# A change to a kernel

A Trainium2 kernel in Tile. Each change is traced through the code before it is run; then its result is given, and at the end why.

## The inputs

The reference program's inputs, by name, type and shape:

~~~text
L0_attn_x: float32 [2, 1024, 512]
L0_attn_Wq: float32 [512, 512]
L0_attn_bq: float32 [512]
L0_attn_Bq: float32 [16, 512]
L0_attn_Aq: float32 [512, 16]
L0_attn_Wk: float32 [512, 512]
L0_attn_bk: float32 [512]
L0_attn_Bk: float32 [16, 512]
L0_attn_Ak: float32 [512, 16]
L0_attn_Wv: float32 [512, 512]
L0_attn_bv: float32 [512]
L0_attn_Bv: float32 [16, 512]
L0_attn_Av: float32 [512, 16]
L0_attn_Wo: float32 [512, 512]
L0_attn_bo: float32 [512]
L0_attn_Bo: float32 [16, 512]
L0_attn_Ao: float32 [512, 16]
L0_ffn_Wg: float32 [512, 8]
L0_ffn_W1: float32 [8, 512, 704]
L0_ffn_W3: float32 [8, 512, 704]
L0_ffn_W2: float32 [8, 704, 512]
L0_ffn_sw1: float32 [512, 704]
L0_ffn_sw3: float32 [512, 704]
L0_ffn_sw2: float32 [704, 512]
~~~

## The kernel

This version passes the check below. Parts that the changes do not touch are left out, as marked.

~~~python
# ... lines 1 to 4 stand in the diff
from concourse.masks import make_identity
from concourse._compat import with_exitstack
F32 = mybir.dt.float32
F32R = mybir.dt.float32r
I32 = mybir.dt.int32
AF = mybir.ActivationFunctionType
ALU = mybir.AluOpType
AX = mybir.AxisListType
PSUM = bass.MemoryType.PSUM
DRAM = bass.MemoryType.DRAM
P = 128
B, L, D = 2, 1024, 512
T = B * L
NH, HD = 16, 32
NG = 4
KC = D // P
R = 16
LORA = 0.5
# ... lines 23 to 30 stand in the diff
@with_exitstack
def kernel_body(
    ctx, tc, xT, x, wT, bqk, bvo, lB, lAT, wg, w13, w2, s13, s2, out
):
    nc = tc.nc
    pe, act, dve, pool, sp = nc.tensor, nc.scalar, nc.vector, nc.gpsimd, nc.sync
    def f(ap):
        return ap.bitcast(F32)
    const = ctx.enter_context(tc.tile_pool(name="const", bufs=1, side="left"))
# ... lines 40 to 45 stand in the diff
    pool.memset(ones32, 1.0)
# ... lines 47 to 54 stand in the diff
    Qs = [stk.tile([98, 4, 512], F32R, name=f"qs{i}") for i in range(3)]
    for k_ in Ks:
        pool.memset(f(k_[96:98, :, :]), -1.0)
    qk_d = {}
    for w in range(2):
        for b in range(B):
            for g in range(NG):
                for hl in range(2):
                    qk_d[w, b, g, hl] = dram.tile([P, L], F32, name=f"qkd{w}{b}{g}{hl}")
    v_d = [dram.tile([L, D], F32, name=f"vd{b}") for b in range(B)]
    def load_k(g):
        kt = Ks[g % 2]
        for blk, hl in ((0, 0), (1, 1), (2, 0)):
            sp.dma_start(
                out=f(kt[32 * blk : 32 * blk + 32]),
                in_=qk_d[1, g // NG, g % NG, hl].rearrange("(h p) t -> p h t", p=32),
            )
    def load_q(u):
        g, qb = u // 2, u % 2
        for blk, hl in ((0, 0), (1, 0), (2, 1)):
            sp.dma_start(
                out=f(Qs[u % 3][32 * blk : 32 * blk + 32]),
                in_=qk_d[0, g // NG, g % NG, hl].rearrange("(h p) t -> p h t", p=32)[
# ... lines 78 to 87 stand in the diff
        sp.dma_start(out=lA_sb, in_=lAT)
        wh = [wp.tile([P, KC, D], F32R, name=f"wh{i}") for i in range(3)] + [wo_h]
        wl = [wp.tile([P, KC, D], F32R, name=f"wl{i}") for i in range(3)] + [wo_l]
        bv_bc = wp.tile([P, D], F32, name="bv_bc")
# ... lines 92 to 98 stand in the diff
        def prep_w(i, raws):
            for k in range(KC):
                lp = ps.tile([P, D], F32, name=f"lp{i}{k}", tag="ps")
                pe.matmul(
                    lp, lB_sb[:, i, k * P : k * P + P], lA_sb[:, i, :], start=True, stop=True
                )
                dve.scalar_tensor_tensor(raws[k], lp, LORA, raws[k], ALU.mult, ALU.add)
                act.copy(wh[i][:, k, :], raws[k])
                dve.tensor_tensor(wl[i][:, k, :], raws[k], f(wh[i][:, k, :]), ALU.subtract)
# ... lines 108 to 114 stand in the diff
                act.copy(hi, raw)
                dve.tensor_tensor(lo, raw, f(hi), ALU.subtract)
                res.append((hi, lo))
            return res
        def proj_qk(tb, xs, w, g):
            b, c0 = tb // 2, (tb % 2) * 512
            o = ps.tile([P, 512], F32, name=f"o{tb}{w}{g}", tag="ps")
            n = 0
            for k in range(KC):
                hi, lo = xs[k]
                a = wh[w][:, k, g * P : g * P + P]
                c = wl[w][:, k, g * P : g * P + P]
# ... lines 127 to 132 stand in the diff
            act.activation(oh, o, AF.Identity, bias=bias)
            dve.scalar_tensor_tensor(ol, o, bias, f(oh), ALU.add, ALU.subtract)
            sp.dma_start(out=qk_d[w, b, g, 0][:, c0 : c0 + 512], in_=f(oh))
            sp.dma_start(out=qk_d[w, b, g, 1][:, c0 : c0 + 512], in_=f(ol))
        def proj_v(tb, xs, t4):
            o = ps.tile([P, 512], F32, name=f"v{tb}{t4}", tag="ps")
            n = 0
            for k in range(KC):
                hi, lo = (z[:, t4 * P : t4 * P + P] for z in xs[k])
# ... lines 142 to 151 stand in the diff
        xs = load_x(0)
# ... lines 153 to 160 stand in the diff
                prep_w(2, load_w(2))
            for t4 in range(4):
                proj_v(tb, xs, t4)
            if tb == 0:
                prep_w(3, load_w(3))
            if tb < 3:
                xs = load_x(tb + 1)
            if tb == 1:
                load_k(0)
                load_q(0)
# ... lines 171 to 245 stand in the diff
            for pr in range(2):
                sb = big.tile([P, 2, 512], F32, name=f"st{t}_{pr}", tag="st")
                for j in range(2):
                    h = pr * 2 + j
                    pe.matmul(
                        sb[:, j, :],
                        Ks[g % 2][:, h, kc * P : kc * P + P],
                        Qs[u % 3][:, h, :],
# ... lines 254 to 263 stand in the diff
            if kc == 0:
                avs[u] = avp.tile([P, 512], F32, name=f"av{u}", tag="av")
            for h in range(4):
                pe.matmul(
                    avs[u][32 * h : 32 * h + 32, :],
                    vts[g][:, kc, 32 * h : 32 * h + 32],
                    pts[t, h // 2][:, h % 2, :],
                    start=kc == 0,
                    stop=kc == 7,
# ... lines 273 to 287 stand in the diff
            parts.append(lambda h: accs[u, h // 2][:, h % 2, :])
            for i, pf in enumerate(parts):
                for h in range(4):
                    pe.matmul(
                        sm[32 * h : 32 * h + 32, :],
                        ones32,
                        pf(h),
                        start=i == 0,
                        stop=i == len(parts) - 1,
# ... lines 297 to 303 stand in the diff
            dve.tensor_tensor(at_l[:, g % NG, cs], avt, f(at_h[:, g % NG, cs]), ALU.subtract)
        def load_v(g):
            vts[g] = ap.tile([P, 8, P], F32, name=f"vt{g}", tag="vt", bufs=2)
            sp.dma_start(
                out=vts[g],
                in_=v_d[g // NG].rearrange("(c p) d -> p c d", p=P)[
                    :, :, (g % NG) * P : (g % NG) * P + P
                ],
            )
        def load_res(b):
            for i in range(8):
                r0 = b * L + i * P
                sp.dma_start(out=x1[b][:, i, 0:D], in_=x[r0 : r0 + P, :])
                pool.tensor_tensor(x1[b][:, i, 0:D], x1[b][:, i, 0:D], bo_bc, ALU.add)
        def oproj(b, i):
            o = one.tile([P, 512], F32, name=f"op{b}{i}", tag="one")
            n = 0
            for k in range(KC):
                hi = at_h[:, k, i * P : i * P + P]
                lo = at_l[:, k, i * P : i * P + P]
                for lhs, rhs in ((hi, wo_h), (lo, wo_h), (hi, wo_l)):
                    pe.matmul(o, lhs, rhs[:, k, :], start=n == 0, stop=n == 11)
                    n += 1
            row = x1[b][:, i, 0:D]
            dve.tensor_tensor(row, o, row, ALU.add)
# ... lines 329 to 336 stand in the diff
                if u >= 1 and u + 2 < NU:
                    load_q(u + 2)
                if u % 2 == 0 and 2 <= u and u // 2 + 1 < B * NG:
                    load_k(u // 2 + 1)
                if u % 2 == 0 and u // 2 + 1 < B * NG:
                    load_v(u // 2 + 1)
                if u % 8 == 5:
# ... lines 344 to 404 stand in the diff
        nw = 1 if c == 5 else 2
        for j in range(nw):
            n = 0
            for k in range(KC):
                ws = [wt[:, q, (k * nw + j) * P : (k * nw + j) * P + P] for q in range(2)]
                for lhs, rhs in ((ws[0], xt[0]), (ws[0], xt[1]), (ws[1], xt[0])):
                    pe.matmul(
                        hp[:, j * 256 : j * 256 + 256], lhs, rhs[:, k, :],
                        start=n == 0, stop=n == 11,
                    )
                    n += 1
        hs = fr.tile([P, 2, 256], F32R, name=f"hs{e}_{blk}_{c}", tag="hs", bufs=7)
        sl = fr.tile([P, 256], F32, name=f"sl{e}_{blk}_{c}", tag="sl", bufs=2)
        if c < 5:
            act.activation(sl, hp[:, 0:256], AF.Silu)
            dve.tensor_tensor(sl, hp[:, 256:512], sl, ALU.mult)
            act.copy(hs[:, 0, :], sl)
            dve.tensor_tensor(hs[:, 1, :], sl, f(hs[:, 0, :]), ALU.subtract)
        else:
            act.activation(sl[64:128], hp[0:64, 0:256], AF.Silu)
            dve.tensor_tensor(sl[64:128], hp[64:128, 0:256], sl[64:128], ALU.mult)
            act.copy(hs[0:64, 0, :], sl[64:128])
            act.copy(hs[64:128, 1, :], sl[64:128])
            dve.tensor_tensor(
                hs[64:128, 0, :], sl[64:128], f(hs[64:128, 1, :]), ALU.subtract
            )
        return hs
    def ffn2(e, blk, hss, half):
        o = bank(f"y{e}_{blk}_{half}", "y", 2)
        cs = slice(half * P, half * P + P)
        n = 0
        for c in range(6):
            hs, wt = hss[c], wchunk[e, 6 + c]
            if c < 5:
                mm = (
                    (hs[:, 0, cs], wt[:, 0, :]),
                    (hs[:, 1, cs], wt[:, 0, :]),
                    (hs[:, 0, cs], wt[:, 1, :]),
                )
            else:
                mm = ((hs[:, 0, cs], wt[:, 0, :]), (hs[0:64, 0, cs], wt[0:64, 1, :]))
            for lhs, rhs in mm:
# ... lines 447 to 506 stand in the diff
        def t2(nm):
            return fl.tile([P, NT], F32, name=nm)
        def t1(nm):
            return fl.tile([P, E], F32, name=nm)
        def bc(a):
            return a.rearrange("p (t o) -> p t o", o=1).to_broadcast([P, NT, E])
        tt = dve.tensor_tensor
        mx, sm, gate = t2("mx"), t2("rsum"), t2("gate")
        dve.tensor_reduce(mx, lg, AX.X, ALU.max)
        ex = t3("ex")
        tt(ex, lg, bc(mx), ALU.subtract)
        act.activation(ex, ex, AF.Exp)
        dve.tensor_reduce(sm, ex, AX.X, ALU.add)
        dve.reciprocal(gate, sm)
        oh, fv = t3("oh"), t2("fv")
        tt(oh, lg, bc(mx), ALU.is_equal)
        tt(oh, oh, efirst, ALU.mult)
# ... lines 524 to 529 stand in the diff
            pe.matmul(pt_[:, : n * w], onesq, src, start=True, stop=True)
            a = fl.tile([P, n, w], F32, name=f"sca{nm}")
            c = fl.tile([P, n, w], F32, name=f"scb{nm}")
            dve.tensor_copy(a, pt_[:, : n * w].rearrange("p (t e) -> p t e", e=w))
            sh = 1
            while sh < n:
                dve.tensor_copy(c[:, :sh, :], a[:, :sh, :])
                tt(c[:, sh:, :], a[:, sh:, :], a[:, : n - sh, :], ALU.add)
                a, c = c, a
                sh *= 2
            piv = pi[:, : n * w].rearrange("p (t e) -> p t e", e=w)
            dve.tensor_copy(dst[:, 0:1, :], piv[:, 0:1, :])
# ... lines 542 to 548 stand in the diff
        dve.tensor_scalar(keep, ps1, float(CAP), None, ALU.is_le)
        tt(oh, oh, erow, ALU.mult)
        dve.tensor_reduce(flat, oh, AX.X, ALU.add)
        tt(flat, flat, ps1, ALU.add)
        for b in range(B):
            tt(
                x1[b][:, :, D : D + 1],
                gate[:, b * 8 : b * 8 + 8].rearrange("p (t o) -> p t o", o=1),
                keep[:, b * 8 : b * 8 + 8].rearrange("p (t o) -> p t o", o=1),
                ALU.mult,
# ... lines 559 to 565 stand in the diff
        dve.tensor_scalar(filled, tot[:, NT - 1, :], float(CAP), None, ALU.min)
        ca, cb = t1("ca"), t1("cb")
        dve.memset(ca[:, 0:1], 0.0)
        dve.tensor_scalar(ca[:, 1:], filled[:, : E - 1], -1.0, float(CAP), ALU.mult, ALU.add)
        sh = 1
        while sh < E:
            dve.tensor_copy(cb[:, :sh], ca[:, :sh])
            tt(cb[:, sh:], ca[:, sh:], ca[:, : E - sh], ALU.add)
# ... lines 574 to 576 left out
        tt(
            ge, bc(rank),
            ca.rearrange("p (o e) -> p o e", o=1).to_broadcast([P, NT, E]), ALU.is_gt,
        )
        tt(
            ge, ge,
            filled.rearrange("p (o e) -> p o e", o=1).to_broadcast([P, NT, E]), ALU.mult,
        )
        ds_ = t2("dslot")
        dve.tensor_reduce(ds_, ge, AX.X, ALU.add)
        tt(ds_, ds_, rank, ALU.add)
        tt(flat, flat, ds_, ALU.subtract)
        tt(flat, flat, keep, ALU.mult)
        tt(flat, flat, ds_, ALU.add)
        dve.tensor_scalar(slot_i, flat, -1.0, None, ALU.add)
        for i in range(NT):
            pool.indirect_dma_start(
                out=xd_d,
                out_offset=bass.IndirectOffsetOnAxis(ap=slot_i[:, i : i + 1], axis=0),
# ... lines 596 to 682 stand in the diff
    import concourse.bacc as bacc
    from concourse.bass_utils import run_bass_kernel_spmd
    g = lambda n: np.asarray(inputs[n])
    a = lambda n: g("L0_attn_" + n)
    m = lambda n: g("L0_ffn_" + n)
    def pack13(w1, w3):
        w1 = w1.reshape(KC, P, H).transpose(1, 0, 2)
        w3 = w3.reshape(KC, P, H).transpose(1, 0, 2)
        cs = []
        for c in range(6):
            s = slice(c * P, min(c * P + P, H))
            cs.append(np.concatenate([w1[:, :, s], w3[:, :, s]], axis=2).reshape(P, -1))
        return np.concatenate(cs, axis=1)
    def pack2(w):
        cs = [w[c * P : c * P + P] for c in range(5)]
        cs.append(np.concatenate([w[640:], w[640:]], axis=0))
        return np.concatenate(cs, axis=1)
    x = a("x").reshape(T, D)
    arrays = {
        "xT": x.reshape(4, 512, KC, P).transpose(0, 2, 3, 1),
        "x": x,
        "wT": np.stack([a("W" + n).T.reshape(KC, P, D) for n in "qkvo"]),
# ... lines 705 to 729 left out
~~~

## The check

Each version is built for the chip and then run in the instruction-level simulator with its race detector on. The run must end, and the outputs must be finite and agree with the reference within bounds. A version can fail by a data race, a semaphore race, a deadlock, NaN or inf, wrong values, a read of memory that it has not written, or a refusal by the build. The simulator fills memory that was never written with NaN and refuses most reads of bytes that still belong to an earlier tile. Tile gives a tile its slot at its first write; tiles of one tag take their slots in the order in which the code first writes them, while other ready work may be reordered; a deadlock over slots is found when the kernel is built. The race detector takes semaphore waits and drains, with what follows from them, as order. Queue order serves between TensorE's matmuls and transposes, except in the row-tile case below; on another engine it does not order a compute instruction's write after an earlier compute instruction's read, whatever the distance. It also counts as data races, when nothing orders them, two engines on one PSUM bank and 32-partition quadrant, reads included; two matmuls from different row tiles of one tiling mode into one bank and quadrant; and two Pool instructions in which different Q7 cores both read or both write the same 16 partitions, the cores being counted from each operand's start partition. A wait on an engine's compute instruction covers its earlier compute instructions. Most reads of SBUF or PSUM bytes last written under another tensor's name are refused, padding included.

## Change 1, to the kernel above

~~~diff
--- before.py
+++ after.py
@@ -1,4 +1,5 @@
 from contextlib import ExitStack
+from itertools import cycle
 import concourse.bass as bass
 import concourse.tile as tile
 from concourse import mybir
@@ -23,8 +24,21 @@
 SCALE = HD ** -0.5
 E, CAP, H = 8, 256, 704
 EPS = 1e-5
+RSEED = 0x5F3759DF - 0x400000 + 0x40000000
 NT = T // P
 LEAD = 11
+PTB = 11
+MAN1 = {mybir.EngineType.PE}
+MAN3 = {mybir.EngineType.PE}
+DIRECT = (3, 7)
+FIN = 1
+NRM = 7
+XTB = 5
+RB = 2
+BTB = 4
+AHEAD = 5
+W2_AT = {2: (0, 1), 3: (2,), 4: (3,), 5: (4, 5)}
+MPJ, MPP = 0, 3
 W13 = 5 * 1024 + 512
 W2W = 6 * 512
 XW = D + 2
@@ -40,6 +54,8 @@
     dram = ctx.enter_context(tc.tile_pool(name="dram", bufs=1, space=DRAM))
     x1p0 = ctx.enter_context(tc.tile_pool(name="x1p0", bufs=1, side="left"))
     x1a = x1p0.tile([P, 8, XW], F32, name="x1a")
+    x1p1 = ctx.enter_context(tc.tile_pool(name="x1p1", bufs=1, side="right"))
+    x1b = x1p1.tile([P, 8, XW], F32, name="x1b")
     ident = const.tile([P, P], F32, name="ident")
     make_identity(nc, ident)
     ones32 = const.tile([P, 32], F32, name="ones32")
@@ -47,8 +63,12 @@
     bqk_sb = const.tile([P, 8], F32, name="bqk_sb")
     bo_bc = const.tile([P, D], F32, name="bo_bc")
     att_left = ExitStack()
-    wop = att_left.enter_context(tc.tile_pool(name="wop", bufs=1, side="left"))
     stk = att_left.enter_context(tc.tile_pool(name="stk", bufs=1, side="left"))
+    mp_ = att_left.enter_context(tc.tile_pool(name="mp_", bufs=2, side="left"))
+    att_right = ExitStack()
+    wop = att_right.enter_context(tc.tile_pool(name="wop", bufs=1, side="right"))
+    one_ps = ExitStack()
+    one = one_ps.enter_context(tc.tile_pool(name="one", bufs=3, space=PSUM))
     wo_h = wop.tile([P, KC, D], F32R, name="wo_h")
     wo_l = wop.tile([P, KC, D], F32R, name="wo_l")
     Ks = [stk.tile([98, 4, 1024], F32R, name=f"ks{i}") for i in range(2)]
@@ -78,10 +98,55 @@
                     :, :, qb * 512 : qb * 512 + 512
                 ],
             )
-    with ExitStack() as ph1:
+    NU = B * NG * 2
+    mts, pts, avs, accs, vts = {}, {}, {}, {}, {}
+    def s1_step(s, part=None):
+        u, j = s // 8, s % 8
+        g = u // 2
+        if j == 0 and part in (None, 0):
+            mts[u] = mp_.tile([P, 32], F32, name=f"mt{u}", tag="mt", bufs=2)
+        h = j // 2
+        for qt in (2 * (j % 2), 2 * (j % 2) + 1):
+            for kh in range(2):
+                if part not in (None, 2 * (qt % 2) + kh):
+                    continue
+                s1 = one.tile([P, 512], F32, name=f"s1_{u}_{h}_{qt}_{kh}", tag="one")
+                pe.matmul(
+                    s1,
+                    Qs[u % 3][0:96, h, qt * P : qt * P + P],
+                    Ks[g % 2][0:96, h, kh * 512 : kh * 512 + 512],
+                    start=True,
+                    stop=True,
+                )
+                c = (h * 4 + qt) * 2 + kh
+                dve.tensor_reduce(mts[u][:, c : c + 1], s1, AX.X, ALU.max)
+        if j == MPJ and part in (None, MPP) and u:
+            finish_max(u - 1)
+    def finish_max(u):
+        m2 = mp_.tile([P, 16], F32, name=f"m2_{u}", tag="m2", bufs=2)
+        dve.tensor_reduce(
+            m2, mts[u].rearrange("p (a b) -> p a b", b=2), AX.X, ALU.max
+        )
+        mp = one.tile([P, 512], F32, name=f"mp{u}", tag="one")
+        pe.transpose(mp[0:16, 0:P], m2, ident)
+        mh = mp_.tile([16, P], F32R, name=f"mh{u}", tag="mh", bufs=2)
+        ml = mp_.tile([16, P], F32R, name=f"ml{u}", tag="ml", bufs=2)
+        act.copy(mh, mp[0:16, 0:P])
+        dve.tensor_tensor(ml, mp[0:16, 0:P], f(mh), ALU.subtract)
+        for i, m_ in enumerate((mh, ml)):
+            sp.dma_start(
+                out=f(Qs[u % 3][96 + i : 97 + i, :, :]).rearrange(
+                    "o h (q t) -> o (h q) t", t=P
+                ),
+                in_=f(m_),
+            )
+    with ExitStack() as ph1, tc.manual_schedule(engines=MAN1):
         wp = ph1.enter_context(tc.tile_pool(name="wp", bufs=1, side="right"))
         sg = ph1.enter_context(tc.tile_pool(name="sg", bufs=2, side="right"))
-        ps = ph1.enter_context(tc.tile_pool(name="ps1", bufs=6, space=PSUM))
+        ps = ph1.enter_context(tc.tile_pool(name="ps1", bufs=5, space=PSUM))
+        wraw_s = cycle([x1b[:, i, 0:D] for i in range(8)])
+        xraw_s = cycle([x1a[:, i, 0:D] for i in range(4)])
+        vv_s = cycle([x1a[:, i, 0:D] for i in range(4, 8)])
         lB_sb = wp.tile([R, 4, D], F32, name="lB_sb")
         lA_sb = wp.tile([R, 4, D], F32, name="lA_sb")
         sp.dma_start(out=lB_sb, in_=lB)
@@ -92,7 +157,7 @@
         def load_w(i):
             raws = []
             for k in range(KC):
-                raw = sg.tile([P, D], F32, name=f"wraw{i}{k}", tag="wraw", bufs=4)
+                raw = next(wraw_s)
                 sp.dma_start(out=raw, in_=wT[i, k])
                 raws.append(raw)
             return raws
@@ -108,7 +173,7 @@
         def load_x(tb):
             res = []
             for k in range(KC):
-                raw = sg.tile([P, 512], F32, name=f"xraw{tb}{k}", tag="xraw", bufs=3)
+                raw = next(xraw_s)
                 sp.dma_start(out=raw, in_=xT[tb, k])
                 hi = sg.tile([P, 512], F32R, name=f"xh{tb}{k}", tag="xh", bufs=6)
                 lo = sg.tile([P, 512], F32R, name=f"xl{tb}{k}", tag="xl", bufs=6)
@@ -127,6 +192,8 @@
                 for lhs, rhs in ((a, hi), (a, lo), (c, hi)):
                     pe.matmul(o, lhs, rhs, start=n == 0, stop=n == 11)
                     n += 1
+                    if n % 6 == 0:
+                        pre_s1(tb)
             bias = bqk_sb[:, w * 4 + g : w * 4 + g + 1]
             oh = sg.tile([P, 512], F32R, name=f"oh{tb}{w}{g}", tag="oh")
             ol = sg.tile([P, 512], F32R, name=f"ol{tb}{w}{g}", tag="ol")
@@ -142,10 +209,19 @@
                 for lhs, rhs in ((hi, wh[2]), (lo, wh[2]), (hi, wl[2])):
                     pe.matmul(o, lhs, rhs[:, k, :], start=n == 0, stop=n == 11)
                     n += 1
-            vv = sg.tile([P, 512], F32, name=f"vv{tb}{t4}", tag="vv")
+                    if n % 6 == 0:
+                        pre_s1(tb)
+            vv = next(vv_s)
             dve.tensor_tensor(vv, o, bv_bc, ALU.add)
             r0 = (tb % 2) * 512 + t4 * P
             sp.dma_start(out=v_d[tb // 2][r0 : r0 + P, :], in_=vv)
+        pre = iter(range(2 * LEAD))
+        def pre_s1(tb):
+            if tb == 3:
+                for i in pre:
+                    for part in (2 * (i % 2), 2 * (i % 2) + 1):
+                        s1_step(i // 2, part)
+                    break
         r0 = load_w(0)
         sp.dma_start(out=bqk_sb, in_=bqk)
         prep_w(0, r0)
@@ -153,8 +229,8 @@
         prep_w(1, load_w(1))
         for tb in range(4):
             for g in range(NG):
-                proj_qk(tb, xs, 0, g)
-                proj_qk(tb, xs, 1, g)
+                for w in range(2):
+                    proj_qk(tb, xs, w, g)
             if tb == 0:
                 sp.dma_start(out=bv_bc, in_=bvo[0:1, :].partition_broadcast(P))
                 sp.dma_start(out=bo_bc, in_=bvo[1:2, :].partition_broadcast(P))
@@ -171,75 +247,145 @@
                 load_q(1)
                 load_k(1)
                 load_q(2)
-    x1p1 = ctx.enter_context(
-        tc.tile_pool(name="x1p1", bufs=1, side="right", reuse_waits="tile")
-    )
-    x1b = x1p1.tile([P, 8, XW], F32, name="x1b")
+    po, rt, xts = {}, {}, {}
+    NB = T // 256
+    def p3(nm, side):
+        return ctx.enter_context(tc.tile_pool(name=nm, bufs=1, side=side, reuse_waits="tile"))
+    def bank(nm, tag, bufs):
+        if po["ps"] is one:
+            tag, bufs = "one", 3
+        return po["ps"].tile([P, 512], F32, name=nm, tag=tag, bufs=bufs)
+    def new_xt(nm):
+        return (
+            po['flx'].tile([P, KC, 256], F32R, name=f"xth{nm}", tag="xth", bufs=XTB),
+            po['flx'].tile([P, KC, 256], F32R, name=f"xtl{nm}", tag="xtl", bufs=XTB),
+        )
+    def xpose(xt, half, row, nm):
+        tp = bank(f"tp{nm}_{half}", "tp", 2)
+        for k in range(KC):
+            pe.transpose(tp[:, k * P : k * P + P], row[:, k * P : k * P + P], ident)
+        cs = slice(half * P, half * P + P)
+        tv = tp.rearrange("p (k t) -> p k t", k=KC)
+        act.copy(xt[0][:, :, cs], tv)
+        dve.tensor_tensor(xt[1][:, :, cs], tv, f(xt[0][:, :, cs]), ALU.subtract)
+    def router_setup():
+        fl = po["fl"]
+        wgf = fl.tile([P, KC, E], F32, name="wgf")
+        sp.dma_start(out=wgf, in_=wg)
+        wgr = fl.tile([P, KC, 2, 2 * E], F32R, name="wgr")
+        pool.memset(f(wgr), 0.0)
+        act.copy(wgr[:, :, 0, 0:E], wgf)
+        dve.tensor_tensor(wgr[:, :, 0, E : 2 * E], wgf, f(wgr[:, :, 0, 0:E]), ALU.subtract)
+        act.copy(wgr[:, :, 1, 0:E], wgf)
+        fold = fl.tile([2 * E, E], F32, name="fold")
+        pool.memset(fold, 0.0)
+        for base in (0, -E):
+            pool.affine_select(
+                out=fold, in_=fold, compare_op=ALU.not_equal, fill=1.0,
+                base=base, pattern=[[-1, E]], channel_multiplier=1,
+            )
+        upper = fl.tile([P, P], F32, name="upper")
+        pool.memset(upper, 1.0)
+        pool.affine_select(
+            out=upper, in_=upper, compare_op=ALU.is_ge, fill=0.0,
+            base=0, pattern=[[1, P]], channel_multiplier=-1,
+        )
+        onesq = fl.tile([P, P], F32, name="onesq")
+        pool.memset(onesq, 1.0)
+        tokid = fl.tile([P, NT], I32, name="tokid")
+        pool.iota(tokid, pattern=[[P, NT]], base=0, channel_multiplier=1)
+        for b in range(B):
+            pool.tensor_copy(
+                x1[b][:, :, D + 1 : D + 2].bitcast(I32),
+                tokid[:, b * 8 : b * 8 + 8].rearrange("p (t o) -> p t o", o=1),
+            )
+        erow = fl.tile([P, NT, E], F32, name="erow")
+        efirst = fl.tile([P, NT, E], F32, name="efirst")
+        for e in range(E):
+            pool.memset(erow[:, :, e : e + 1], float(CAP * e))
+            pool.memset(efirst[:, :, e : e + 1], float(E - e))
+        lg = fl.tile([P, NT, E], F32, name="lg")
+        rt.update(wgr=wgr, fold=fold, upper=upper, onesq=onesq, erow=erow, efirst=efirst, lg=lg)
+    lss = {}
+    def logits_a(blk):
+        xt = xts[blk]
+        lp = bank(f"lg{blk}", "tp", 2)
+        n = 0
+        for k in range(KC):
+            for q in range(2):
+                pe.matmul(
+                    lp[0 : 2 * E, 0:256], rt["wgr"][:, k, q, :], xt[q][:, k, :],
+                    start=n == 0, stop=n == 7,
+                )
+                n += 1
+        lss[blk] = po["fl"].tile([2 * E, 256], F32, name=f"ls{blk}", tag="ls", bufs=2)
+        act.copy(lss[blk], lp[0 : 2 * E, 0:256])
+    def logits_b(blk):
+        lt = bank(f"lt{blk}", "tp", 2)
+        for hf in range(2):
+            pe.matmul(
+                lt[:, hf * E : hf * E + E], lss[blk][:, hf * P : hf * P + P], rt["fold"],
+                start=True, stop=True,
+            )
+        dve.tensor_copy(
+            rt["lg"][:, 2 * blk : 2 * blk + 2, :],
+            lt[:, 0 : 2 * E].rearrange("p (t e) -> p t e", e=E),
+        )
+    def prep_block(blk):
+        xts[blk] = new_xt(f"s{blk}")
+        for hf in range(2):
+            i = blk * 2 + hf
+            xpose(xts[blk], hf, x1[i // 8][:, i % 8, 0:D], f"s{blk}")
+    wchunk, wraw = {}, {}
+    def w13_load(e, c):
+        w = 512 if c == 5 else 1024
+        if e < 0:
+            raw = po["frw"].tile([P, 2, 512], F32, name=f"w13r{c}", tag="w13r", bufs=RB)
+        else:
+            n = (e * 6 + c) % 7
+            raw = x1[n // 4][:, n % 4 * 2 : n % 4 * 2 + 2, 0:D]
+        raw = raw[:, : w // 512, :]
+        src = s13 if e < 0 else w13[e]
+        sp.dma_start(
+            out=raw, in_=src[:, c * 1024 : c * 1024 + w].rearrange("p (a b) -> p a b", b=512)
+        )
+        wraw[e, c] = raw
+    def w13_split(e, c):
+        raw = wraw[e, c]
+        hl = po["frw"].tile([P, 2, 2, 512], F32R, name=f"w13s{e}_{c}", tag="w13s", bufs=6)
+        hi, lo = (hl[:, q, : raw.shape[1], :] for q in range(2))
+        act.copy(hi, raw)
+        dve.tensor_tensor(lo, raw, f(hi), ALU.subtract)
+        wchunk[e, c] = hl.rearrange("p q a b -> p q (a b)")
     x1 = (x1a, x1b)
     def layer_norm(dst, src, small, nm):
-        st = small.tile([P, 6], F32, name=f"st{nm}", tag="lnst")
-        mv = small.tile([P, 2], F32, name=f"mv{nm}", tag="lnmv")
-        sc = small.tile([P, 4], F32, name=f"sc{nm}", tag="lnsc")
+        st = small.tile([P, 6], F32, name=f"st{nm}", tag="lnst", bufs=2)
+        mv = small.tile([P, 2], F32, name=f"mv{nm}", tag="lnmv", bufs=2)
+        sc = small.tile([P, 4], F32, name=f"sc{nm}", tag="lnsc", bufs=2)
         dve.bn_stats(st, src)
         dve.bn_aggr(mv, st)
-        v, hv, rs, q = (sc[:, i : i + 1] for i in range(4))
-        dve.tensor_scalar(v, mv[:, 1:2], EPS, None, ALU.add)
-        dve.tensor_scalar(hv, v, -0.5, None, ALU.mult)
-        dve.tensor_scalar(q.bitcast(I32), v.bitcast(I32), 1, None, ALU.logical_shift_right)
+        hv, rs, q = (sc[:, i : i + 1] for i in range(3))
+        dve.tensor_scalar(hv, mv[:, 1:2], -0.5, -0.5 * EPS, ALU.mult, ALU.add)
+        dve.tensor_scalar(q.bitcast(I32), hv.bitcast(I32), 1, None, ALU.logical_shift_right)
         dve.tensor_scalar(
-            rs.bitcast(I32), q.bitcast(I32), -1.0, float(0x5F3759DF), ALU.mult, ALU.add
+            rs.bitcast(I32), q.bitcast(I32), -1.0, float(RSEED), ALU.mult, ALU.add
         )
         for _ in range(3):
             dve.scalar_tensor_tensor(q, rs, hv, rs, ALU.mult, ALU.mult)
             dve.scalar_tensor_tensor(rs, q, 1.5, rs, ALU.add, ALU.mult)
         dve.tensor_scalar(dst, src, mv[:, 0:1], rs, ALU.subtract, ALU.mult)
-    with ExitStack() as ph2:
+    ph2 = ExitStack()
+    with ph2, tc.manual_schedule(engines={mybir.EngineType.PE}):
+        ptp = att_left.enter_context(
+            tc.tile_pool(name="ptp", bufs=PTB, side="left", reuse_waits="tile")
+        )
         ap = ph2.enter_context(
             tc.tile_pool(name="ap", bufs=1, side="right", reuse_waits="tile")
         )
         big = ph2.enter_context(tc.tile_pool(name="big", bufs=2, space=PSUM, reuse_waits="tile"))
-        one = ph2.enter_context(tc.tile_pool(name="one", bufs=3, space=PSUM, reuse_waits="tile"))
         avp = ph2.enter_context(tc.tile_pool(name="avp", bufs=1, space=PSUM, reuse_waits="tile"))
         at_h = ap.tile([P, NG, L], F32R, name="at_h")
         at_l = ap.tile([P, NG, L], F32R, name="at_l")
-        NU = B * NG * 2
-        mts, pts, avs, accs, vts = {}, {}, {}, {}, {}
-        def s1_step(s):
-            u, j = s // 8, s % 8
-            g = u // 2
-            if j == 0:
-                mts[u] = ap.tile([P, 32], F32, name=f"mt{u}", tag="mt", bufs=2)
-            h = j // 2
-            for qt in (2 * (j % 2), 2 * (j % 2) + 1):
-                for kh in range(2):
-                    s1 = one.tile([P, 512], F32, name=f"s1_{u}_{h}_{qt}_{kh}", tag="one")
-                    pe.matmul(
-                        s1,
-                        Qs[u % 3][0:96, h, qt * P : qt * P + P],
-                        Ks[g % 2][0:96, h, kh * 512 : kh * 512 + 512],
-                        start=True,
-                        stop=True,
-                    )
-                    c = (h * 4 + qt) * 2 + kh
-                    dve.tensor_reduce(mts[u][:, c : c + 1], s1, AX.X, ALU.max)
-            if j == 7:
-                m2 = ap.tile([P, 16], F32, name=f"m2_{u}", tag="m2", bufs=2)
-                dve.tensor_reduce(
-                    m2, mts[u].rearrange("p (a b) -> p a b", b=2), AX.X, ALU.max
-                )
-                mp = one.tile([P, 512], F32, name=f"mp{u}", tag="one")
-                pe.transpose(mp[0:16, 0:P], m2, ident)
-                mh = ap.tile([16, P], F32R, name=f"mh{u}", tag="mh", bufs=2)
-                ml = ap.tile([16, P], F32R, name=f"ml{u}", tag="ml", bufs=2)
-                act.copy(mh, mp[0:16, 0:P])
-                dve.tensor_tensor(ml, mp[0:16, 0:P], f(mh), ALU.subtract)
-                for i, m_ in enumerate((mh, ml)):
-                    sp.dma_start(
-                        out=f(Qs[u % 3][96 + i : 97 + i, :, :]).rearrange(
-                            "o h (q t) -> o (h q) t", t=P
-                        ),
-                        in_=f(m_),
-                    )
         def st_step(t):
             u, kc = t // 8, t % 8
             g = u // 2
@@ -254,10 +400,13 @@
                         start=True,
                         stop=True,
                     )
-                pt = ap.tile([P, 2, 512], F32, name=f"pt{t}_{pr}", tag="pt", bufs=7)
+                pt = ptp.tile([P, 2, 512], F32, name=f"pt{t}_{pr}", tag="pt")
                 act.activation(pt, sb, AF.Exp, scale=SCALE)
                 pts[t, pr] = pt
-        DIRECT = (3, 7)
+                if t + LEAD < NS:
+                    s1_step(t + LEAD, pr)
+                elif t + LEAD == NS and pr:
+                    finish_max(NU - 1)
         def av_step(t):
             u, kc = t // 8, t % 8
             g = u // 2
@@ -273,15 +422,14 @@
                     skip_group_check=True,
                 )
             for pr in range(2):
-                if kc == 1:
-                    acc = ap.tile([P, 2, 512], F32, name=f"acc{u}_{pr}", tag="acc", bufs=3)
-                    pool.tensor_tensor(acc, pts[t - 1, pr], pts[t, pr], ALU.add)
-                    accs[u, pr] = acc
-                elif kc > 1 and kc not in DIRECT:
-                    pool.tensor_tensor(accs[u, pr], accs[u, pr], pts[t, pr], ALU.add)
+                if kc == 0:
+                    accs[u, pr] = pts[t, pr]
+                elif kc not in DIRECT:
+                    eng = dve if u == NU - 1 else pool
+                    eng.tensor_tensor(accs[u, pr], accs[u, pr], pts[t, pr], ALU.add)
+        fin = {}
         def finish(u):
-            g, qb = u // 2, u % 2
-            avt = ap.tile([P, 512], F32, name=f"avt{u}", tag="avt", bufs=1)
+            avt = ap.tile([P, 512], F32, name=f"avt{u}", tag="avt", bufs=2)
             act.copy(avt, avs[u])
             sm = one.tile([P, 512], F32, name=f"sm{u}", tag="one")
             parts = [lambda h, k_=k_: pts[u * 8 + k_, h // 2][:, h % 2, :] for k_ in DIRECT]
@@ -297,7 +445,24 @@
                         skip_group_check=True,
                     )
             rc = ap.tile([P, 512], F32, name=f"rc{u}", tag="rc", bufs=1)
-            dve.reciprocal(rc, sm)
+            act.copy(rc, sm)
+            sd = dram.tile([4, 512], F32, name=f"sd{u}")
+            rd = dram.tile([4, 512], F32, name=f"rd{u}")
+            sp.dma_start(out=sd, in_=rc[0:P:32, :])
+            r16 = ap.tile([P, 16], F32, name=f"r16_{u}", tag="r16", bufs=1)
+            sp.dma_start(out=r16, in_=sd.rearrange("h (j c) -> (h j) c", c=16))
+            dve.reciprocal(r16, r16)
+            sp.dma_start(out=rd.rearrange("h (j c) -> (h j) c", c=16), in_=r16)
+            rc = ap.tile([P, 512], F32, name=f"rb{u}", tag="rb", bufs=1)
+            for h in range(4):
+                sp.dma_start(
+                    out=rc[32 * h : 32 * h + 32, :],
+                    in_=rd[h : h + 1, :].partition_broadcast(32),
+                )
+            fin[u] = (avt, rc)
+        def normalize(u):
+            g, qb = u // 2, u % 2
+            avt, rc = fin[u]
             dve.tensor_tensor(avt, avt, rc, ALU.mult)
             cs = slice(qb * 512, qb * 512 + 512)
             act.copy(at_h[:, g % NG, cs], avt)
@@ -329,8 +494,6 @@
             layer_norm(row, row, ap, f"a{b}{i}")
         NS = NU * 8
         load_v(0)
-        for s in range(LEAD):
-            s1_step(s)
         for t in range(NS):
             u, k = t // 8, t % 8
             if k == 0:
@@ -344,61 +507,67 @@
                     load_res(u // 8)
             st_step(t)
             if t + LEAD < NS:
-                s1_step(t + LEAD)
+                s1_step(t + LEAD, 2)
             if t:
                 av_step(t - 1)
-            if k == 2 and u:
+            if t + LEAD < NS:
+                s1_step(t + LEAD, 3)
+            if k == FIN and u:
                 finish(u - 1)
-            if k >= 3 and u in (8, 9):
-                i = (u - 8) * 4 + k - 3
-                if k < 7:
-                    oproj(0, i)
-            if k >= 4 and u == NU - 1:
-                oproj(1, k - 4)
+            if k == NRM and u:
+                normalize(u - 1)
+            if u in (9, 10) and k < 4:
+                oproj(0, (u - 9) * 4 + k)
         av_step(NS - 1)
+        for i in range(4):
+            oproj(1, i)
         finish(NU - 1)
+        att_left.close()
+        po.update(frw=p3("frw", "left"), flx=p3("flx", "left"), fl=p3("fl", "left"), ps=one)
+        router_setup()
+        for c in range(6):
+            w13_load(-1, c)
+        for c in range(2):
+            w13_split(-1, c)
+        for blk in range(4):
+            prep_block(blk)
+            if blk:
+                logits_a(blk - 1)
+                if blk > 1:
+                    logits_b(blk - 2)
+        normalize(NU - 1)
         for i in range(4, 8):
+            w13_split(-1, i - 2)
             oproj(1, i)
-    att_left.close()
+            if i == 4:
+                logits_a(3)
+                logits_b(2)
+        logits_b(3)
+    att_right.close()
+    one_ps.close()
+    fr = p3("fr", "right")
+    ps = ctx.enter_context(tc.tile_pool(name="ps3", bufs=1, space=PSUM, reuse_waits="tile"))
+    po["ps"] = ps
+    fl = po["fl"]
+    lg, upper, onesq, erow, efirst = (rt[n] for n in ("lg", "upper", "onesq", "erow", "efirst"))
+    slot_i = fl.tile([P, NT], I32, name="slot_i")
     xd_d = dram.tile([T, XW], F32, name="xd_d")
     bs_d = dram.tile([T, D], F32, name="bs_d")
-    fl = ctx.enter_context(tc.tile_pool(name="fl", bufs=1, side="left", reuse_waits="tile"))
-    fr = ctx.enter_context(tc.tile_pool(name="fr", bufs=1, side="right", reuse_waits="tile"))
-    ps = ctx.enter_context(tc.tile_pool(name="ps3", bufs=1, space=PSUM, reuse_waits="tile"))
-    def bank(nm, tag, bufs):
-        return ps.tile([P, 512], F32, name=nm, tag=tag, bufs=bufs)
-    slot_i = fl.tile([P, NT], I32, name="slot_i")
-    wchunk = {}
-    def w13_chunk(e, c):
-        w = 512 if c == 5 else 1024
-        src = s13 if e < 0 else w13[e]
-        raw = fr.tile([P, 1024], F32, name=f"w13r{e}_{c}", tag="w13r", bufs=2)
-        sp.dma_start(out=raw[:, :w], in_=src[:, c * 1024 : c * 1024 + w])
-        hl = fr.tile([P, 2, 1024], F32R, name=f"w13s{e}_{c}", tag="w13s", bufs=6)
-        act.copy(hl[:, 0, :w], raw[:, :w])
-        dve.tensor_tensor(hl[:, 1, :w], raw[:, :w], f(hl[:, 0, :w]), ALU.subtract)
-        wchunk[e, c] = hl
-    def w2_chunk(e, c):
+    ctx.enter_context(tc.manual_schedule(engines=MAN3))
+    def w2_load(e, c):
+        if e < 0:
+            raw = fr.tile([P, 512], F32, name=f"w2r{c}", tag="bt", bufs=BTB)
+        else:
+            raw = fr.tile([P, 512], F32, name=f"w2r{e}_{c}", tag="w2r", bufs=4)
         src = s2 if e < 0 else w2[e]
-        raw = fr.tile([P, 512], F32, name=f"w2r{e}_{c}", tag="w2r", bufs=2)
         sp.dma_start(out=raw, in_=src[:, c * 512 : c * 512 + 512])
+        wraw[e, 6 + c] = raw
+    def w2_split(e, c):
+        raw = wraw[e, 6 + c]
         hl = fr.tile([P, 2, 512], F32R, name=f"w2s{e}_{c}", tag="w2s", bufs=6)
         act.copy(hl[:, 0, :], raw)
         pool.tensor_tensor(hl[:, 1, :], raw, f(hl[:, 0, :]), ALU.subtract)
         wchunk[e, 6 + c] = hl
-    def new_xt(nm):
-        return (
-            fl.tile([P, KC, 256], F32R, name=f"xth{nm}", tag="xth", bufs=6),
-            fl.tile([P, KC, 256], F32R, name=f"xtl{nm}", tag="xtl", bufs=6),
-        )
-    def xpose(xt, half, row, nm):
-        tp = bank(f"tp{nm}_{half}", "tp", 2)
-        for k in range(KC):
-            pe.transpose(tp[:, k * P : k * P + P], row[:, k * P : k * P + P], ident)
-        cs = slice(half * P, half * P + P)
-        tv = tp.rearrange("p (k t) -> p k t", k=KC)
-        act.copy(xt[0][:, :, cs], tv)
-        dve.tensor_tensor(xt[1][:, :, cs], tv, f(xt[0][:, :, cs]), ALU.subtract)
     def ffn1(e, blk, xt, c):
         hp = bank(f"h{e}_{blk}_{c}", "hp", 3)
         wt = wchunk[e, c]
@@ -447,60 +616,6 @@
                 pe.matmul(o, lhs, rhs, start=n == 0, stop=n == 16)
                 n += 1
         return o
-    wgf = fl.tile([P, KC, E], F32, name="wgf")
-    sp.dma_start(out=wgf, in_=wg)
-    wgr = fl.tile([P, KC, 2, 2 * E], F32R, name="wgr")
-    pool.memset(f(wgr), 0.0)
-    act.copy(wgr[:, :, 0, 0:E], wgf)
-    dve.tensor_tensor(wgr[:, :, 0, E : 2 * E], wgf, f(wgr[:, :, 0, 0:E]), ALU.subtract)
-    act.copy(wgr[:, :, 1, 0:E], wgf)
-    fold = fl.tile([2 * E, E], F32, name="fold")
-    pool.memset(fold, 0.0)
-    for base in (0, -E):
-        pool.affine_select(
-            out=fold, in_=fold, compare_op=ALU.not_equal, fill=1.0,
-            base=base, pattern=[[-1, E]], channel_multiplier=1,
-        )
-    upper = fl.tile([P, P], F32, name="upper")
-    pool.memset(upper, 1.0)
-    pool.affine_select(
-        out=upper, in_=upper, compare_op=ALU.is_ge, fill=0.0,
-        base=0, pattern=[[1, P]], channel_multiplier=-1,
-    )
-    onesq = fl.tile([P, P], F32, name="onesq")
-    pool.memset(onesq, 1.0)
-    tokid = fl.tile([P, NT], I32, name="tokid")
-    pool.iota(tokid, pattern=[[P, NT]], base=0, channel_multiplier=1)
-    for b in range(B):
-        pool.tensor_copy(
-            x1[b][:, :, D + 1 : D + 2].bitcast(I32),
-            tokid[:, b * 8 : b * 8 + 8].rearrange("p (t o) -> p t o", o=1),
-        )
-    erow = fl.tile([P, NT, E], F32, name="erow")
-    efirst = fl.tile([P, NT, E], F32, name="efirst")
-    for e in range(E):
-        pool.memset(erow[:, :, e : e + 1], float(CAP * e))
-        pool.memset(efirst[:, :, e : e + 1], float(E - e))
-    lg = fl.tile([P, NT, E], F32, name="lg")
-    def logits(blk, xt):
-        lp = bank(f"lg{blk}", "tp", 2)
-        n = 0
-        for k in range(KC):
-            for q in range(2):
-                pe.matmul(lp[0 : 2 * E, 0:256], wgr[:, k, q, :], xt[q][:, k, :], start=n == 0, stop=n == 7)
-                n += 1
-        ls = fl.tile([2 * E, 256], F32, name=f"ls{blk}", tag="ls", bufs=2)
-        act.copy(ls, lp[0 : 2 * E, 0:256])
-        lt = bank(f"lt{blk}", "tp", 2)
-        for hf in range(2):
-            pe.matmul(
-                lt[:, hf * E : hf * E + E], ls[:, hf * P : hf * P + P], fold,
-                start=True, stop=True,
-            )
-        dve.tensor_copy(
-            lg[:, 2 * blk : 2 * blk + 2, :],
-            lt[:, 0 : 2 * E].rearrange("p (t e) -> p t e", e=E),
-        )
     def router():
         def t3(nm):
             return fl.tile([P, NT, E], F32, name=nm, tag="r3", bufs=5)
@@ -524,6 +639,7 @@
         dve.tensor_reduce(fv, oh, AX.X, ALU.max)
         tt(oh, efirst, bc(fv), ALU.is_equal)
         def prefix(dst, src, n, w, nm):
+            yield
             pi = bank(f"pi{nm}", "tp", 2)
             pe.matmul(pi[:, : n * w], upper, src, start=True, stop=True)
             pt_ = bank(f"pt{nm}", "tp", 2)
@@ -542,7 +658,7 @@
             tt(dst[:, 1:, :], piv[:, 1:, :], a[:, : n - 1, :], ALU.add)
             return a
         pos = t3("pos")
-        tot = prefix(pos, oh.rearrange("p t e -> p (t e)"), NT, E, "o")
+        tot = yield from prefix(pos, oh.rearrange("p t e -> p (t e)"), NT, E, "o")
         tt(pos, pos, oh, ALU.mult)
         ps1, keep, flat = t2("ps1"), t2("keep"), t2("flat")
         dve.tensor_reduce(ps1, pos, AX.X, ALU.add)
@@ -559,7 +675,7 @@
             )
         drop, rank = t2("drop"), t2("rank")
         dve.tensor_scalar(drop, keep, -1.0, 1.0, ALU.mult, ALU.add)
-        prefix(
+        yield from prefix(
             rank.rearrange("p (t o) -> p t o", o=1), drop, NT, 1, "d"
         )
         filled = t1("filled")
@@ -596,87 +712,100 @@
                 in_=x1[i // 8][:, i % 8, :],
                 in_offset=None,
             )
-    NB = T // 256
-    xts = {}
-    def prep_block(blk):
-        xts[blk] = new_xt(f"s{blk}")
-        for hf in range(2):
-            i = blk * 2 + hf
-            xpose(xts[blk], hf, x1[i // 8][:, i % 8, 0:D], f"s{blk}")
-        logits(blk, xts[blk])
     def shared_out(blk, hss):
         for hf in range(2):
             i = blk * 2 + hf
             o = ffn2(-1, blk, hss, hf)
-            bt = fr.tile([P, D], F32, name=f"bt{i}", tag="bt", bufs=3)
+            bt = fr.tile([P, D], F32, name=f"bt{i}", tag="bt", bufs=BTB)
             dve.tensor_tensor(bt, o, x1[i // 8][:, i % 8, 0:D], ALU.add)
-            pool.indirect_dma_start(
-                out=bs_d,
-                out_offset=bass.IndirectOffsetOnAxis(ap=slot_i[:, i : i + 1], axis=0),
-                in_=bt,
-                in_offset=None,
-            )
-    exp_in = {}
-    def load_expert(e):
-        xt = new_xt(f"e{e}")
-        rows = []
+            sp.dma_start(out=bs_d[i * P : i * P + P, :], in_=bt)
+    xrows, xte = {}, {}
+    meta = fl.tile([P, 2 * E, 2], F32, name="meta")
+    def load_rows(e):
         for hf in range(2):
             r0 = e * CAP + hf * P
-            xd = fr.tile([P, XW], F32, name=f"xd{e}{hf}", tag="xd", bufs=4)
-            sp.dma_start(out=xd, in_=xd_d[r0 : r0 + P, :])
-            xpose(xt, hf, xd[:, 0:D], f"e{e}")
-            rows.append(xd)
-        exp_in[e] = (xt, rows)
+            xd = fr.tile([P, D], F32, name=f"xd{e}{hf}", tag="xd", bufs=4)
+            sp.dma_start(out=xd, in_=xd_d[r0 : r0 + P, 0:D])
+            xrows[e, hf] = xd
+    def prep_expert(e):
+        xte[e] = new_xt(f"e{e}")
+        for hf in range(2):
+            xpose(xte[e], hf, xrows[e, hf], f"e{e}")
+    bases = {}
+    def load_base(j):
+        bases[j] = fr.tile([P, D], F32, name=f"be{j}", tag="bt", bufs=BTB)
+        pool.indirect_dma_start(
+            out=bases[j],
+            out_offset=None,
+            in_=bs_d,
+            in_offset=bass.IndirectOffsetOnAxis(ap=meta[:, j, 1:2].bitcast(I32), axis=0),
+        )
     def expert_out(e, hss):
         for hf in range(2):
-            r0 = e * CAP + hf * P
-            xd = exp_in[e][1][hf]
-            bt = fr.tile([P, D], F32, name=f"be{e}{hf}", tag="bt", bufs=3)
-            sp.dma_start(out=bt, in_=bs_d[r0 : r0 + P, :])
             o = ffn2(e, 0, hss, hf)
-            dve.scalar_tensor_tensor(bt, o, xd[:, D : D + 1], bt, ALU.mult, ALU.add)
+            j = 2 * e + hf
+            bt = bases[j]
+            dve.scalar_tensor_tensor(bt, o, meta[:, j, 0:1], bt, ALU.mult, ALU.add)
             layer_norm(bt, bt, fr, f"e{e}{hf}")
             pool.indirect_dma_start(
                 out=out,
                 out_offset=bass.IndirectOffsetOnAxis(
-                    ap=xd[:, D + 1 : D + 2].bitcast(I32), axis=0
+                    ap=meta[:, j, 1:2].bitcast(I32), axis=0
                 ),
                 in_=bt,
                 in_offset=None,
             )
     for c in range(6):
-        w13_chunk(-1, c)
-    for c in range(6):
-        w2_chunk(-1, c)
-    for blk in range(NB):
-        prep_block(blk)
-    router()
+        w2_load(-1, c)
+        w2_split(-1, c)
+    sched = {
+        (0, 1): [(prep_block, 4)],
+        (0, 3): [(logits_a, 4)], (0, 4): [(logits_b, 4)],
+        (1, 1): [(prep_block, 5)], (1, 3): [(logits_a, 5)], (1, 4): [(logits_b, 5)],
+        (2, 1): [(prep_block, 6)], (2, 3): [(logits_a, 6)], (2, 4): [(logits_b, 6)],
+        (3, 1): [(prep_block, 7)], (3, 3): [(logits_a, 7)], (3, 4): [(logits_b, 7)],
+    }
+    rout = router()
+    for key in ((3, 4), (4, 0), (4, 3)):
+        sched.setdefault(key, []).append((lambda _: next(rout, None), 0))
     pend = None
-    for blk in range(NB + E):
-        shared = blk < NB
-        e = -1 if shared else blk - NB
-        if blk == NB - 1:
-            load_expert(0)
-        if not shared and e + 1 < E:
-            load_expert(e + 1)
-        xt = xts[blk] if shared else exp_in[e][0]
+    for st in range(NB + E):
+        shared = st < NB
+        e = -1 if shared else st - NB
+        nxt = e + 1 if st >= NB - 1 else None
+        xt = xts[st] if shared else xte[e]
         hss = []
         for c in range(6):
-            hss.append(ffn1(e, blk if shared else 0, xt, c))
+            hss.append(ffn1(e, st if shared else 0, xt, c))
             if c == 1 and pend:
                 pend()
-            if blk >= NB - 1 and e + 1 < E:
-                w13_chunk(e + 1, c)
+            for fn, a_ in sched.get((st, c), ()):
+                fn(a_)
+            n = (st - NB + 1) * 6 + c
+            if 0 <= n + AHEAD < E * 6:
+                w13_load(*divmod(n + AHEAD, 6))
+            if nxt is not None and nxt < E:
+                if c == 0 and nxt + 1 < E:
+                    load_rows(nxt + 1)
+                if c == 3:
+                    prep_expert(nxt)
+                w13_split(nxt, c)
+            if not shared and c in (2, 4):
+                load_base(2 * e + c // 2 - 1)
+            if not shared:
+                for q in W2_AT.get(c, ()):
+                    w2_split(e, q)
+                    if e * 6 + q + 4 < E * 6:
+                        w2_load(*divmod(e * 6 + q + 4, 6))
+        if st == NB - 3:
+            sp.dma_start(out=meta, in_=xd_d[:, D : D + 2].rearrange("(j p) c -> p j c", p=P))
+            load_rows(0)
+            for q in range(4):
+                w2_load(0, q)
         if shared:
-            pend = lambda blk=blk, hss=hss: shared_out(blk, hss)
+            pend = lambda st=st, hss=hss: shared_out(st, hss)
         else:
             pend = lambda e=e, hss=hss: expert_out(e, hss)
-        if blk >= NB - 1 and e + 1 < E:
-            p0 = pend
-            def pend(p0=p0, e=e):
-                p0()
-                for c in range(6):
-                    w2_chunk(e + 1, c)
     pend()
 def kernel(**inputs):
     import numpy as np
~~~

### Trace

1. Hunks in order, without judgement.
 - Imports and constants: `RSEED`, `PTB = 11`, `FIN = 1`, `NRM = 7`, `XTB = 5`, `RB = 2`, `BTB = 4`, `AHEAD = 5`, `W2_AT`.
 - Pools: `x1b` made at the start on the right; `wop` moves right; `mp_` and `one` (3 banks) open early.
 - `s1_step` split into parts, `finish_max` split off.
 - Phase 1: PE in manual order, `ps1` 6→5 banks, staging `wraw`/`xraw`/`vv` moved into slices of `x1b`/`x1a`, `pre_s1` interleaved.
 - Phase 3 helpers hoisted; `w13_load` stages experts in `x1`; `layer_norm` seed rewritten.
 - Phase 2: `pt` in pool `ptp`, accumulation in place in the kc 0 tile, reciprocal through DRAM `sd`/`rd`, `normalize` split from `finish`.
 - Tail: router setup, splits and four blocks moved before the last projections.
 - Phase 3: router as generator, `bs_d` in token order with a gather through `meta`, new load and split schedule.

2. SBUF in phase 1, bytes per partition. const 512+128+32+2048 = 2720; `x1a`+`x1b` 2×16448 = 32896; `Ks`/`Qs` 32768+24576 = 57344; `mp_` 256+128+1024+1024 = 2432; `wop` 16384; `wp` 6×8192+2048+2×8192 = 67584; `sg` 12×2048+4×2048 = 32768. The sum is 212128. The Trainium skill's SBUF page gives 224−16, about 208 KiB usable, roughly 212,800. It fits by about 700 bytes.

3. SBUF later. Phase 2: left 2720+16448+57344+2432+45056 = 124000; right 16448+16384 plus `ap` (32768+8192+4096+2048+64+2048+192 = 49408) = 82240; sum 206240. Tail: left 19168 + `frw` 57344 + `flx` 40960 + `fl` about 9984 = 127456, with 82240 gives 209696. Phase 3: `fr` 8192+24576+8192+14336+2048+8192+192 = 65728, plus `x1b` 16448, gives 209632 in all. All fit. Pools close in stack order: `ap`, then `wop`; `big`/`avp`, then `one`.

4. PSUM. Phase 1: 3+5 = 8 banks. Phase 2: `one` 3, `big` 2×2, `avp` 1 = 8. Phase 3: `hp` 3, `tp` 2, `y` 2 = 7.

5. Does `pre_s1` complete steps 0..10? At `tb == 3` each projection has 12 matmuls, hence two calls: 8 `proj_qk` and 4 `proj_v` give 24 calls for `range(22)`. i=0 does s=0 parts 0,1; i=1 parts 2,3; i=17 is s=8 part 3 and calls `finish_max(0)`; i=21 ends s=10. Phase 2 continues at s=11. Units 0 and 1 need `Qs[0]`, `Qs[1]` and `Ks[0]`, from batch 0 projections of blocks 0 and 1, loaded earlier. All 32 columns of `mts` are written since `c = (h * 4 + qt) * 2 + kh` covers 0..31.

6. Is the maximum ready before the scores? `finish_max(u)` runs at s=8(u+1), t=8u−3, ahead of `st_step(8u)`. The last comes from `t + LEAD == NS` at t=117, before 120. `load_q(u+2)` at t=8u precedes its first `s1_step` at t=8u+5; `load_k(2)` at t=32−16=16 precedes t=21.

7. Can `pt` run out of its 11 slots? At t=8(u+1)+1, just before `finish(u)`, unit u holds kc 0 (the accumulator), 3 and 7: six tiles. Unit u+1 holds kc 0 and 1: four. That is ten. The next `st_step` comes after the sum matmuls on PE, which free six. kc 1, 2, 4, 5, 6 are released by the accumulating adds, which wait on no later PE work.

8. `avp` has one slot, and `av_step(8u)` at t=8u+1 writes `avs[u]` before the code reaches `act.copy(avt, avs[u])` of the earlier unit. Is this a cycle under manual PE order? The copy needs only the earlier unit's last matmul (t=8u) and an `avt` slot; with two slots and `normalize(u-2)` traced already, it is free. ScalarE is not in the manual set. No cycle.

9. In-place accumulation: `accs[u, pr] = pts[t, pr]` at kc 0, then an add at kc 1. The kc 0 AV matmuls read that tile first in the code, so Tile orders the write after them. `parts` covers kc 3, kc 7 and the accumulator: every kc once.

10. Reciprocal: `rc[0:P:32, :]` picks four rows, one per head, from identical groups of 32; "(h j) c" with c=16 gives 128 partitions; each row is broadcast to its 32 partitions. The partition step is in dim 0, as the skill's DMA page demands. `rb` has one slot: read at k=7, rewritten after the next k=1.

11. `at_h` reuse: `normalize(8)` overwrites columns 0:512 at u=9, k=7; `oproj(0, 0..3)` reads them at u=9, k 0..3. `normalize(9)` at u=10, k=7 follows `oproj(0, 4..7)`. `oproj(1, 0..3)` follows `normalize(14)` at t=127.

12. `layer_norm`: `hv` = −v/2, bits 0x80000000 + bits(v) − 0x800000. Logical shift right by one gives 0x40000000 + bits(v)/2 − 0x400000. `RSEED` minus this is 0x5F3759DF − bits(v)/2. Does the sign bit matter? The skill's DVE scalar-operand page states that logical shifts are exact on the 32-bit lane, so zero is shifted in. RSEED exceeds int32, but it is an fp32 immediate and the result is near 1.06e9. Rounding of a few hundred units is absorbed by three Newton steps.

13. `x1` as staging. The first expert load is at st=6, c=1: index 0, rows 0,1 of `x1a`. Their readers (`shared_out(0)`, the scatter at (4,3)) are behind it. Index 4 at st=6, c=5 takes `x1b` rows 0,1, block 4, done at st=5. Index 5 at st=7, c=0 takes block 5's rows, read at st=6, c=1. Index 6 at st=7, c=1 takes rows 4,5, block 6: is `shared_out(6)` ahead? `pend()` stands before `w13_load` within the same c. It is. Block 7's rows 6,7 are never staged over. Index n+5 reuses the slot of n−2, split two steps earlier.

14. Splits: `w13_split(0, 0)` at st=7 follows `ffn1` c=0, the last reader of the shared chunk. For c=5, raw is [P,1,512] and `wt` columns stop at 512. `w2_split(0, 0)` at st=8, c=2 follows `shared_out(7)` at c=1. `w2r` holds four, each refilled after its split.

15. `xth`: five slots; blocks 0..3 in the tail, 4 at (0,1), 5 at (1,1) after all readers of block 0. `hs` has 7 slots; the eighth tile waits for `ffn2`, whose PE work does not wait on it. `pi` and `pt_` use both `tp` banks, but no transpose falls between them at st=4.

16. Router order: at (3,4) `logits_b(7)` is listed before the first `next`; scatters come at (4,3); `meta` and `load_rows(0)` at the end of st=5. All 2048 `xd_d` rows are written since slots are a permutation. The `bs_d` gather starts at st=8, c=2, after `shared_out(7)`. `meta[:, j, :]` with j=2e+hf matches rows e·256+hf·128. `bt` rotation: two stores, then two bases, consumed at the next c=1; four slots suffice.

17. Weighing: no fault found. The riskiest new access is the load of index 6 into `x1b` rows 4,5, closed by `pend()` preceding `w13_load`. The remaining doubts are the margin of about 700 bytes and the behaviour of the manual order. The forecast is a pass.

Verdict before the run: it passes the check (chance of passing: 80 in 100).

### Result

The version passed the check.

## Why change 1 passed

A near version read memory that it had not written, or went out of bounds:

~~~text
RuntimeError: Attempt to read data for sbuf tensor slot_i_6198 (id: 599) accessed memory that's potentially conflicting with
  - pt125_0_5661 (line 403, id: 532)
~~~

From that version to this one:

~~~diff
--- before.py
+++ after.py
@@ -719,10 +719,5 @@
             bt = fr.tile([P, D], F32, name=f"bt{i}", tag="bt", bufs=BTB)
             dve.tensor_tensor(bt, o, x1[i // 8][:, i % 8, 0:D], ALU.add)
-            pool.indirect_dma_start(
-                out=bs_d,
-                out_offset=bass.IndirectOffsetOnAxis(ap=slot_i[:, i : i + 1], axis=0),
-                in_=bt,
-                in_offset=None,
-            )
+            sp.dma_start(out=bs_d[i * P : i * P + P, :], in_=bt)
     xrows, xte = {}, {}
     meta = fl.tile([P, 2 * E, 2], F32, name="meta")
@@ -737,11 +732,18 @@
         for hf in range(2):
             xpose(xte[e], hf, xrows[e, hf], f"e{e}")
+    bases = {}
+    def load_base(j):
+        bases[j] = fr.tile([P, D], F32, name=f"be{j}", tag="bt", bufs=BTB)
+        pool.indirect_dma_start(
+            out=bases[j],
+            out_offset=None,
+            in_=bs_d,
+            in_offset=bass.IndirectOffsetOnAxis(ap=meta[:, j, 1:2].bitcast(I32), axis=0),
+        )
     def expert_out(e, hss):
         for hf in range(2):
-            r0 = e * CAP + hf * P
-            bt = fr.tile([P, D], F32, name=f"be{e}{hf}", tag="bt", bufs=BTB)
-            sp.dma_start(out=bt, in_=bs_d[r0 : r0 + P, :])
             o = ffn2(e, 0, hss, hf)
             j = 2 * e + hf
+            bt = bases[j]
             dve.scalar_tensor_tensor(bt, o, meta[:, j, 0:1], bt, ALU.mult, ALU.add)
             layer_norm(bt, bt, fr, f"e{e}{hf}")
@@ -789,4 +791,6 @@
                     prep_expert(nxt)
                 w13_split(nxt, c)
+            if not shared and c in (2, 4):
+                load_base(2 * e + c // 2 - 1)
             if not shared:
                 for q in W2_AT.get(c, ()):
~~~

The change starts the shared-expert loop before routing is known. `shared_out(0)` runs from `pend()` at st=1, c=1, but `slot_i` gets its only write in the last stretch of `router()`, reached by the third `next(rout, None)` at key (4, 3). By then `shared_out(0)` to `shared_out(3)` have been traced: eight row stores.

The near version addressed those stores with `slot_i[:, i : i + 1]`. Its message says that a read of `slot_i` met bytes of `pt125_0`, a tile of the closed pool `ptp`. The message names the tile but not the instruction; the first scatter in `shared_out(0)` is likely.

`sp.dma_start(out=bs_d[i * P : i * P + P, :], in_=bt)` removes that read by storing in token order. The permutation moves to `load_base`, which gathers by `meta[:, j, 1:2]`. `meta` is loaded after st=5, behind the scatters into `xd_d`, and the first gather is at st=8, c=2, behind `shared_out(7)` at c=1.

The deciding rule, a read of bytes still owned by an earlier tile, comes from the check and the message. In the kernel before the change, `router()` stood ahead of the loop, so `slot_i` was already written.

The trace in hindsight. The forecast was right. Step 16 came nearest to the decision: it put the router's scatters at (4,3), `meta` after st=5 and the gather behind `shared_out(7)`. It never compared (4,3) with `shared_out(0)` at st=1, nor said that the token-order store frees `shared_out` from `slot_i`, so the main risk was closed only in part. Its "slots are a permutation" leans partly on left-out router lines. The result settles the open doubts of step 17 for the simulator: the margin of about 700 bytes in phase 1 fits and the manual order builds. The chip was not run.

To carry over. When a producer such as the router is moved into a loop, list every reader of its output and place the first trip of each, deferred calls like `pend()` included, against the producer's new position.
